# Transformer decoder layer with local, self and cross attention and gated MLP

A Trainium2 kernel in raw Bass, and a series of changes to it. Each change is traced through the code, then its result is given.

The kernel runs a decoder layer over 16 batches as a software pipeline of five phases, `local`, `project`, `rowmax`, `attend` and `tail`, with lags 0 to 4. Every engine calls `pipeline` with its own steps, so all follow the same order of iterations and slots: an unrolled start, a `Fori` loop with three iterations per trip, and an unrolled end. The sync engine issues the DMAs, the tensor engine fills PSUM banks, and the scalar and vector engines evacuate them and, with gpsimd, combine the results. Inputs and attention stacks rotate through three buffers chosen by `offset % NBUF`, while `parts_dram`, `shift_t` and `o_sb` exist once. Explicit semaphores order the engines and the DMAs, with thresholds that `Batch.count` derives from the batch number and a fixed number of increments per batch.

## The inputs

The reference program's inputs, by name, type and shape:

~~~text
x: float32 [16, 256, 128]
ctx_512: float32 [16, 64, 64]
L0_attn_wq: float32 [128, 128]
L0_attn_bq: float32 [128]
L0_attn_wk: float32 [128, 128]
L0_attn_bk: float32 [128]
L0_attn_wv: float32 [128, 128]
L0_attn_bv: float32 [128]
L0_attn_wo: float32 [128, 128]
L0_attn_bo: float32 [128]
L0_xattn_Wk: float32 [128, 128]
L0_xattn_bk: float32 [128]
L0_xattn_Wq: float32 [128, 128]
L0_xattn_bq: float32 [128]
L0_xattn_Wv: float32 [128, 128]
L0_xattn_bv: float32 [128]
L0_xattn_Wck: float32 [64, 128]
L0_xattn_bck: float32 [128]
L0_xattn_Wcq: float32 [128, 128]
L0_xattn_bcq: float32 [128]
L0_xattn_Wcv: float32 [64, 128]
L0_xattn_bcv: float32 [128]
L0_xattn_Wp: float32 [128, 128]
L0_xattn_bp: float32 [128]
L0_ffn_w_gate: int32 [384, 128]
L0_ffn_w_up: int32 [384, 128]
L0_ffn_w_down: int32 [128, 384]
~~~

## The kernel

This version passes the check below. Parts that the changes do not touch are left out, as marked.

~~~python
import concourse.bass as bass
from concourse import mybir
from contextlib import ExitStack
B, S, E, H, D = 16, 256, 128, 16, 8
SC, CC, HID = 64, 64, 384
P = 128
NT = S // P
PAIRS = H // 2
TERMS = 6
ROWS = 2 * D * TERMS
KROWS = ROWS + 4
WIN = 5
CAND = WIN + 1
SCALE = float(D) ** -0.5
EPS = 1e-5
NEG = -1e9
NBUF = 3
LAG = {"local": 0, "project": 1, "rowmax": 2, "attend": 3, "tail": 4}
SLOTS = [
    ["local.load", "tail.self0", "project.qk", "attend.0", "rowmax.0"],
    ["tail.cross", "project.v", "attend.1", "rowmax.1"],
    ["tail.self1", "project.parts", "attend.2", "rowmax.2", "local.qkv"],
# ... lines 23 to 25 left out
    ["tail.x2t", "attend.6", "rowmax.6", "local.probs", "local.spread0"],
    ["tail.up0", "attend.7", "pv.self2", "rowmax.7", "local.spread1"],
    ["tail.up1", "rowmax.shift", "local.spread2", "local.context"],
    ["tail.up2", "pv.self3", "local.out"],
    ["tail.down", "pv.cross1", "local.norm1"],
    ["tail.norm3", "local.x1t"],
]
STEP_PHASE = {"pv": "attend"}
class Batch:
    def __init__(self, loop, offset):
        self.loop, self.offset, self.buf = loop, offset, offset % NBUF
    def count(self, each, add):
        value = self.offset * each + add
        return value if self.loop is None else self.loop * (NBUF * each) + value
    def index(self):
        return self.count(1, 0)
def wait(eng, sem, batch, each=1, add=None):
    value = batch.count(each, each if add is None else add)
    if isinstance(value, int) and value <= 0:
        return
    eng.wait_ge(sem, value)
def wait_all(eng, met, batch, *waits):
    for sem, each, add in waits:
        value = batch.count(each, add)
        if isinstance(value, int) and value <= 0:
            continue
        eng.wait_ge(sem, value)
        eng.sem_inc(met, 1)
def pipeline(eng, steps):
    def iteration(loop, n):
        for slot in SLOTS:
            for name in slot:
                phase, _, arg = name.partition(".")
                k = n - LAG[STEP_PHASE.get(phase, phase)]
                if loop is None and not 0 <= k < B:
                    continue
                if name in steps:
                    steps[name](Batch(loop, k))
                elif phase in steps:
                    steps[phase](Batch(loop, k), arg)
    first = max(LAG.values()) + 1
    full = (B - first) // NBUF * NBUF
    for n in range(first):
        iteration(None, n)
    with eng.Fori(0, full // NBUF) as i:
        for r in range(NBUF):
            iteration(i, first + r)
    for n in range(first + full, B + first - 1):
        iteration(None, n)
def decoder_layer(nc, x, xt, ctxt, w1, w2, wck, wcv, bias_cols, bias_rows, wgu, wd, k_f32, k_bias, k_spread, k_bf16, k_rows, out):
    f32, bf16, i32 = mybir.dt.float32, mybir.dt.bfloat16, mybir.dt.int32
    ALU, ACT = mybir.AluOpType, mybir.ActivationFunctionType
    X = mybir.AxisListType.X
    QC = 2 * S
    COLS = QC + S + SC
    parts_dram = nc.dram_tensor("parts_dram", [P, TERMS, COLS], bf16).ap()
    stack = ExitStack()
    with stack:
        def sb(name, shape, dt=f32):
            return stack.enter_context(nc.sbuf_tensor(name, shape, dt))
        def ps(name, shape=(P, 512)):
            return stack.enter_context(nc.psum_tensor(name, list(shape), f32))
        def sem(name):
            return stack.enter_context(nc.semaphore(name))
        w1_sb = sb("w1_sb", [P, 4, E])
        w2_sb = sb("w2_sb", [P, 5, E])
        wck_sb = sb("wck_sb", [CC, E])
        wcv_sb = sb("wcv_sb", [CC, E])
        wgu_int = sb("wgu_int", [P, 2 * HID], i32)
# ... lines 95 to 164 left out
        RING, CRING = 8, 4
# ... lines 166 to 171 left out
        y_c = sb("y_c", [P, NT * PAIRS, 2 * D])
        y = sb("y", [P, NT, E])
        yt = sb("yt", [P, S])
        res2 = sb("res2", [P, NT, E])
        x2 = sb("x2", [P, NT, E])
        x2t = sb("x2t", [P, S])
        th = sb("th", [P, 3, S])
        ga = sb("ga", [P, 3, S])
        hid = sb("hid", [P, 3, S])
        res3 = sb("res3", [P, NT, E])
        o_sb = sb("o_sb", [P, NT, E])
        stats = [sb(f"stats{i}", [P, NT, 6]) for i in range(3)]
        mv = [sb(f"mv{i}", [P, NT, 2]) for i in range(3)]
        veps = [sb(f"veps{i}", [P, NT]) for i in range(3)]
        rstd = [sb(f"rstd{i}", [P, NT]) for i in range(3)]
        bank_x = [ps("bank_x0"), ps("bank_x1")]
        bank_m = [ps("bank_m0"), ps("bank_m1")]
        bank_s = [ps("bank_s0"), ps("bank_s1")]
        bank_v = ps("bank_v")
        bank_t = ps("bank_t")
        weights_loaded = sem("weights_loaded")
        sp_met, dve_met = sem("sp_met"), sem("dve_met")
        stacks_set = sem("stacks_set")
        pads_set = sem("pads_set")
        weights_ready = sem("weights_ready")
        zeros_set, bv_made = sem("zeros_set"), sem("bv_made")
        bv_ready = sem("bv_ready")
        bp_made = sem("bp_made")
        bp_ready = sem("bp_ready")
        x_loaded = sem("x_loaded")
        xb_ready = sem("xb_ready")
        local_filled = sem("local_filled")
        qk1_ready, v1_ready, prod_ready, heads0_ready = map(sem, ("qk1_ready", "v1_ready", "prod_ready", "heads0_ready"))
        lsc_step = sem("lsc_step")
        lneg_ready, r0max_ready, lexp_ready, r0exp_ready = map(sem, ("lneg_ready", "r0max_ready", "lexp_ready", "r0exp_ready"))
        r0_step = sem("r0_step")
        r0num_ready, r0rec_ready, lden_ready, lrec_ready = map(sem, ("r0num_ready", "r0rec_ready", "lden_ready", "lrec_ready"))
        probs_ready, probs_t_ready = sem("probs_ready"), sem("probs_t_ready")
        pv_ready, pvsum_ready, pvall_ready = sem("pv_ready"), sem("pvsum_ready"), sem("pvall_ready")
        acc_step = sem("acc_step")
        lctx_made, lctx_ready = sem("lctx_made"), sem("lctx_ready")
        res_ready = [sem(f"res_ready{i}") for i in range(3)]
        stats_ready = [sem(f"stats_ready{i}") for i in range(3)]
# ... lines 215 to 237 left out
        WEIGHTS = 14 * 16
        STACK_INIT = 6 * 16
        UNITS_L, UNITS_P, UNITS_M, UNITS_S, UNITS_T = 10, 4, 17, 20, 10
        block = stack.enter_context(nc.Block())
        @block.sync
        def _(sp):
            for dst, src in (
                (w1_sb[:, :, :], w1), (w2_sb[:, :, :], w2), (wck_sb[:, :], wck), (wcv_sb[:, :], wcv),
                (wgu_int[:, :], wgu), (wd_int[:, :, :], wd), (cols[:, :], bias_cols),
                (rows[:, 0, :], bias_rows[0:1, :].broadcast_to([P, E])),
                (rows[:, 1, :], bias_rows[1:2, :].broadcast_to([P, E])),
                (consts[:, :], k_f32), (cand_bias[:, :], k_bias[:, 0:CAND * NT * H]),
                (row0_bias[:, :], k_bias[:, CAND * NT * H:]), (spread[:, :, :], k_spread),
                (const16[:, :], k_bf16),
            ):
                sp.dma_start(dst, src).then_inc(weights_loaded, 16)
            for b in range(NBUF):
                sp.dma_start(k_st[:, b, :, :, :].rearrange("r p v t -> r p (v t)"),
                             k_rows[:, 0:2 * S].unsqueeze(1).broadcast_to([KROWS, PAIRS, 2 * S])).then_inc(stacks_set, 16)
                sp.dma_start(kc_st[:, b, :, :],
                             k_rows[:, 2 * S:].unsqueeze(1).broadcast_to([KROWS, PAIRS, 2 * SC])).then_inc(stacks_set, 16)
            def load(batch):
                b = batch.buf
                k = batch.index() if batch.loop is None else sp.snap(batch.index(), min_val=0, max_val=B - 1)
                wait_all(sp, sp_met, batch, (x_loaded, 64, 0),
                         (project_filled, UNITS_P, -2 * UNITS_P))
                one = bass.ds(k, 1)
                sp.dma_start(xt_sb[:, b, :], xt[one, :, :].rearrange("a c t -> (a c) t")).then_inc(x_loaded, 16)
                sp.dma_start(x_sb[:, b, :, :], x[one, :, :].rearrange("a (i p) c -> (a p) i c", p=P)).then_inc(x_loaded, 16)
                for half in range(2):
                    sp.dma_start(ctxt_sb[:, b, half * SC:(half + 1) * SC],
                                 ctxt[one, :, :].rearrange("a c t -> (a c) t")).then_inc(x_loaded, 16)
            def parts_out(batch):
                wait_all(sp, sp_met, batch,
                         (stacks_loaded, 96, 0),
                         (hi_ready, 4, 4), (mid_ready, 1, 1), (lo_ready, 1, 1))
                one_part = lambda part, n, c0, c1: parts[:, part, c0:c1].unsqueeze(1).broadcast_to([P, n, c1 - c0])
                sp.dma_start(parts_dram[:, 0:3, 0:QC], one_part(0, 3, 0, QC)).then_inc(parts_written, 16)
                sp.dma_start(parts_dram[:, 3:5, 0:QC], one_part(1, 2, 0, QC)).then_inc(parts_written, 16)
                sp.dma_start(parts_dram[:, 5:6, 0:QC], one_part(2, 1, 0, QC)).then_inc(parts_written, 16)
                sp.dma_start(parts_dram[:, 0:3, QC:COLS], parts[:, 0:3, QC:COLS]).then_inc(parts_written, 16)
                sp.dma_start(parts_dram[:, 3:5, QC:COLS], parts[:, 0:2, QC:COLS]).then_inc(parts_written, 16)
                sp.dma_start(parts_dram[:, 5:6, QC:COLS], one_part(0, 1, QC, COLS)).then_inc(parts_written, 16)
            def parts_in(batch):
                wait_all(sp, sp_met, batch, (parts_written, 96, 96),
                         (scores_filled, UNITS_S, -2 * UNITS_S))
                if batch.loop is None and batch.offset < NBUF:
                    sp.wait_ge(stacks_set, STACK_INIT)
                b = batch.buf
                by_head = parts_dram.rearrange("(p two d) s t -> two (d s) p t", two=2, d=D)
                for par in range(2):
                    r = slice(par * ROWS // 2, (par + 1) * ROWS // 2)
                    sp.dma_start(k_st[r, b, :, par, :], by_head[par][:, :, QC:QC + S]).then_inc(stacks_loaded, 16)
                    sp.dma_start(q_st[r, b, :, :], by_head[par][:, :, 0:QC]).then_inc(stacks_loaded, 16)
                    sp.dma_start(kc_st[r, b, :, par * SC:(par + 1) * SC],
                                 by_head[par][:, :, QC + S:COLS]).then_inc(stacks_loaded, 16)
            def shift_in(batch):
                wait_all(sp, sp_met, batch, (shift_t_ready, 1, 1), (shift_loaded, 16, 0),
                         (scores_filled, UNITS_S, -2 * UNITS_S))
                sp.dma_start(q_st[ROWS:KROWS, batch.buf, :, :].rearrange("r p (x t) -> r (p x) t", t=P),
                             shift_t[:, :]).then_inc(shift_loaded, 16)
            def store(batch):
                k = batch.index() if batch.loop is None else sp.snap(batch.index(), min_val=0, max_val=B - 1)
                wait_all(sp, sp_met, batch, (out_ready, 1, 1), (out_stored, 16, 0))
                sp.dma_start(out[bass.ds(k, 1), :, :].rearrange("a (i p) c -> (a p) i c", p=P),
                             o_sb[:, :, :]).then_inc(out_stored, 16)
            pipeline(sp, {
                "local.load": load,
                "project.parts": lambda batch: (parts_out(batch), parts_in(batch)),
                "rowmax.shift": shift_in,
                "tail.norm3": store,
            })
            sp.wait_ge(out_stored, 16 * B)
        @block.tensor
        def _(pe):
            mm = nc.tensor.matmul
            pe.wait_ge(weights_loaded, WEIGHTS)
            pe.wait_ge(bv_ready, 1)
            mm(bank_t[:, 0:E], bv_wide[:, :], w2_sb[:, 4, :], start=True, stop=True).then_inc(bp_made, 1)
            pe.wait_ge(weights_ready, 2)
            pe.wait_ge(bp_ready, 1)
            def claim_local(batch, u):
                sem_, each, add = [(v_ready, 2, -1), (v_ready, 2, 0), (qk1_ready, 2, 2), (v1_ready, 1, 1), (r0_step, 4, 1),
                                   (probs_t_ready, 1, 1), (pv_ready, 2, 1), (pv_ready, 2, 2), (acc_step, 2, 2),
                                   (pvall_ready, 1, 1)][u]
                wait(pe, sem_, batch, each, add)
                return bank_x[u % 2]
            def claim_project(batch, u):
                sem_, each, add = [(res_ready[0], 1, 1), (x1t_ready, 1, 1), (rest_ready, 4, 2), (rest_ready, 4, 4)][u]
                wait(pe, sem_, batch, each, add)
                return bank_x[u % 2]
            def local_qkv(batch):
                b = batch.buf
                wait(pe, x_loaded, batch, 64)
                bank = claim_local(batch, 0)
                mm(bank[:, 0:S], w1_sb[:, 0, :], xt_sb[:, b, :], start=True, stop=True)
                mm(bank[:, S:2 * S], w1_sb[:, 1, :], xt_sb[:, b, :], start=True, stop=True).then_inc(local_filled, 1)
                bank = claim_local(batch, 1)
                mm(bank[:, 0:S], w1_sb[:, 2, :], xt_sb[:, b, :], start=True, stop=True).then_inc(local_filled, 1)
# ... lines 337 to 349 left out
            def local_spread0(batch):
                bank = claim_local(batch, 3)
                wait(pe, probs_ready, batch)
                nrow = (CAND + 1) * H
                nc.tensor.transpose(bank[0:nrow, 0:P], probs[:, 0, :, :].rearrange("p c h -> p (c h)"), ident)
                nc.tensor.transpose(bank[0:nrow, P:2 * P], probs[:, 1, :, :].rearrange("p c h -> p (c h)"),
                                    ident).then_inc(local_filled, 1)
            def spread_one(batch, u, cands):
                bank = claim_local(batch, u)
                if u == 4:
                    wait(pe, probs_t_ready, batch)
                for j, c in enumerate(cands):
                    last = mm(bank[:, j * S:(j + 1) * S], spread[:, c, :], probs_t[:, :], start=True, stop=True)
                last.then_inc(local_filled, 1)
            def local_out(batch):
                bank = claim_local(batch, 8)
                wait(pe, lctx_ready, batch)
                mm(bank[:, 0:E], lctx[:, 0:P], w1_sb[:, 3, :], start=True, stop=True)
                mm(bank[:, E:2 * E], lctx[:, P:2 * P], w1_sb[:, 3, :], start=True, stop=True).then_inc(local_filled, 1)
            def local_x1t(batch):
                bank = claim_local(batch, 9)
                wait(pe, x1_ready, batch)
                nc.tensor.transpose(bank[:, 0:P], x1[:, batch.buf, 0, :], ident)
                nc.tensor.transpose(bank[:, P:2 * P], x1[:, batch.buf, 1, :], ident).then_inc(local_filled, 1)
            def project_qk(batch):
                b = batch.buf
                bank = claim_project(batch, 0)
                wait(pe, x1t_ready, batch)
                mm(bank[:, 0:S], w2_sb[:, 0, :], x1t[:, b, :], start=True, stop=True)
                mm(bank[:, S:2 * S], w2_sb[:, 3, :], x1t[:, b, :], start=True, stop=True).then_inc(project_filled, 1)
                bank = claim_project(batch, 1)
                mm(bank[:, 0:S], w2_sb[:, 1, :], x1t[:, b, :], start=True, stop=True)
                mm(bank[:, S:S + SC], wck_sb[:, :], ctxt_sb[:, b, 0:SC], start=True, stop=True).then_inc(project_filled, 1)
            def project_v(batch):
                b = batch.buf
                bank = claim_project(batch, 2)
                mm(bank[:, 0:E], x1t[:, b, 0:P], w2_sb[:, 2, :], start=True, stop=True)
                mm(bank[:, E:2 * E], x1t[:, b, P:2 * P], w2_sb[:, 2, :], start=True, stop=True).then_inc(project_filled, 1)
                bank = claim_project(batch, 3)
                mm(bank[:, 0:E], ctxt_sb[:, b, :], wcv_sb[:, :], start=True, stop=True).then_inc(project_filled, 1)
            def rowmax_pair(batch, arg):
                if arg == "shift":
# ... lines 392 to 397 left out
                if pair == 0:
                    wait(pe, stacks_loaded, batch, 96)
                if pair == 0:
                    wait(pe, shift_t_ready, batch, 1, 0)
                else:
                    wait(pe, rowmax_read[0], batch, 8, pair)
# ... lines 404 to 412 left out
                for t in range(NT):
                    last = mm(bank[:, 2 * P + t * P:2 * P + (t + 1) * P], q_st[0:ROWS, b, pair, S + t * P:S + (t + 1) * P],
                              kc_st[0:ROWS, b, pair, :], start=True, stop=True)
                last.then_inc(rowmax_filled, 1)
            def attend_pair(batch, arg):
                pair, b = int(arg), batch.buf
                if pair == 0:
                    wait(pe, stacks_loaded, batch, 96)
                    wait(pe, shift_loaded, batch, 16)
                units = [pair * 2 + pair // 2, pair * 2 + pair // 2 + 1]
                for v, u in enumerate(units):
                    wait(pe, exp_done, batch, UNITS_S, u - 1)
                    bank = bank_s[u % 2]
                    mm(bank[:, 0:S], k_st[0:KROWS, b, pair, v, 0:P], q_st[0:KROWS, b, pair, 0:S],
# ... lines 427 to 430 left out
                    mm(diag, ident16, causal_k.unsqueeze(1).broadcast_to([P, 2, P]), start=False, stop=True,
                       skip_group_check=True).then_inc(scores_filled, 1)
                if pair % 2 == 1:
                    u = units[1] + 1
                    wait(pe, exp_done, batch, UNITS_S, u - 1)
                    for j, pr in enumerate((pair - 1, pair)):
                        last = mm(bank_s[u % 2][:, j * S:(j + 1) * S], kc_st[0:KROWS, b, pr, :], q_st[0:KROWS, b, pr, S:2 * S],
                                  start=True, stop=True)
                    last.then_inc(scores_filled, 1)
            PV_ORDER = ["self0", "cross0", "self1", "self2", "self3", "cross1"]
            def pv(batch, arg):
# ... lines 442 to 446 left out
                if arg.startswith("self"):
                    wait(pe, exp_done, batch, UNITS_S, 5 * g + 4)
                    for j in range(4):
                        h = 4 * g + j
# ... lines 451 to 456 left out
                else:
                    wait(pe, exp_done, batch, UNITS_S, 10 * g + 10)
                    for j in range(4):
                        pr = 4 * g + j
# ... lines 461 to 463 left out
            def claim_tail(batch, u):
                sem_, each, add = [(res_ready[2], 1, 0), (ys_ready, 2, 1), (yc_ready, 1, 1), (ys_ready, 2, 2), (yt_ready, 1, 1),
                                   (res_ready[1], 1, 1), (x2t_ready, 1, 1), (hid_ready, 3, 1), (hid_ready, 3, 2),
                                   (hid_ready, 3, 3)][u]
                wait(pe, sem_, batch, each, add)
            def tail_self(batch, t, u):
                claim_tail(batch, u)
                if u == 0:
                    wait(pe, pv_emptied, batch, 6)
                for g in range(4):
                    last = nc.tensor.transpose(bank_t[:, g * P:(g + 1) * P], y_t[:, g, t * P:(t + 1) * P], ident)
                last.then_inc(tail_filled, 1)
            def tail_cross(batch):
                claim_tail(batch, 1)
                for t in range(NT):
                    for g in range(2):
                        last = nc.tensor.transpose(bank_t[:, (t * 2 + g) * P:(t * 2 + g + 1) * P],
                                                   y_t[:, 4 + g, t * P:(t + 1) * P], ident)
                last.then_inc(tail_filled, 1)
            def transpose_tail(batch, u, src):
                claim_tail(batch, u)
                for t in range(NT):
                    last = nc.tensor.transpose(bank_t[:, t * P:(t + 1) * P], src[:, t, :], ident)
                last.then_inc(tail_filled, 1)
            def tail_y(batch):
                wait(pe, y_ready, batch)
                transpose_tail(batch, 3, y)
            def tail_proj(batch):
                claim_tail(batch, 4)
                for t in range(NT):
                    last = mm(bank_t[:, t * E:(t + 1) * E], yt[:, t * P:(t + 1) * P], w2_sb[:, 4, :], start=True, stop=True)
                last.then_inc(tail_filled, 1)
            def tail_x2t(batch):
                wait(pe, x2_ready, batch)
                transpose_tail(batch, 5, x2)
            def tail_up(batch, i):
                claim_tail(batch, 6 + i)
                mm(bank_t[:, 0:S], wgu_sb[:, i * P:(i + 1) * P], x2t[:, :], start=True, stop=True)
                mm(bank_t[:, S:2 * S], wgu_sb[:, HID + i * P:HID + (i + 1) * P], x2t[:, :], start=True,
                   stop=True).then_inc(tail_filled, 1)
            def tail_down(batch):
                claim_tail(batch, 9)
                for t in range(NT):
                    for c in range(3):
                        last = mm(bank_t[:, t * E:(t + 1) * E], hid[:, c, t * P:(t + 1) * P], wd_sb[:, c, :],
                                  start=(c == 0), stop=(c == 2))
                last.then_inc(tail_filled, 1)
            pipeline(pe, {
                "local.qkv": local_qkv,
# ... lines 513 to 535 left out
        def _(act):
            A = nc.scalar.activation
            act.wait_ge(weights_loaded, WEIGHTS)
            act.wait_ge(pads_set, 7)
            def local_qkv(batch):
# ... lines 541 to 546 left out
            def local_exp(batch):
                wait(act, lneg_ready, batch)
                A(lexp[:, :, :], lneg[:, :, :], ACT.Exp, scale=-1.0).then_inc(lexp_ready, 1)
                wait(act, r0max_ready, batch)
                A(r0exp[:, :], r0v[:, :], ACT.Exp, bias=r0max[:, :], accum_out=r0sum[:, :]).then_inc(r0exp_ready, 1)
            def local_spread0(batch):
                wait(act, local_filled, batch, UNITS_L, 4)
                A(probs_t[:, :], bank_x[1][0:(CAND + 1) * H, 0:S], ACT.Identity).then_inc(probs_t_ready, 1)
            def local_x1t(batch):
                wait(act, local_filled, batch, UNITS_L, 10)
                A(x1t[:, batch.buf, :], bank_x[1][:, 0:S], ACT.Identity).then_inc(x1t_ready, 1)
            def project_qk(batch):
                wait(act, parts_written, batch, 96, 0)
                wait(act, project_filled, batch, UNITS_P, 1)
                A(parts[:, 0, 0:S], bank_x[0][:, 0:S], ACT.Identity, bias=cols[:, 3:4]).then_inc(hi_ready, 1)
                A(parts[:, 0, S:QC], bank_x[0][:, S:2 * S], ACT.Identity, bias=cols[:, 5:6]).then_inc(hi_ready, 1)
                wait(act, project_filled, batch, UNITS_P, 2)
                A(parts[:, 0, QC:QC + S], bank_x[1][:, 0:S], ACT.Identity, bias=cols[:, 4:5]).then_inc(hi_ready, 1)
                A(parts[:, 0, QC + S:COLS], bank_x[1][:, S:S + SC], ACT.Identity, bias=cols[:, 6:7]).then_inc(hi_ready, 1)
            def project_v(batch):
                b = batch.buf
                wait(act, pv_filled, batch, 6, -12)
                wait(act, project_filled, batch, UNITS_P, 3)
                A(v_sb[:, b, :, :, 0:D], bank_x[0][:, 0:2 * E].rearrange("p (t h d) -> p t h d", t=NT, d=D),
                  ACT.Identity).then_inc(v_ready, 1)
                wait(act, project_filled, batch, UNITS_P, 4)
                heads = bank_x[1][:, 0:E].rearrange("p (q two d) -> p q two d", two=2, d=D)
                A(vc_sb[0:SC, b, :, 0:D], heads[0:SC, :, 0, :], ACT.Identity)
                A(vc_sb[SC:2 * SC, b, :, D + 1:2 * D + 1], heads[SC:2 * SC, :, 1, :], ACT.Identity
                  ).then_inc(v_ready, 1)
            def project_parts(batch):
                wait(act, rest_ready, batch, 4)
                A(parts[:, 1, :], rest[:, :], ACT.Identity).then_inc(mid_ready, 1)
            def attend_pair(batch, arg):
                pair = int(arg)
                units = [pair * 2 + pair // 2, pair * 2 + pair // 2 + 1]
                for v, u in enumerate(units):
                    h = 2 * pair + v
                    if h % 4 == 0:
                        wait(act, pv_filled, batch, 6, [-2, 0 - 1, 1, 3][h // 4])
                    wait(act, scores_filled, batch, UNITS_S, u + 1)
                    A(p_self[:, h % RING, :], bank_s[u % 2][:, 0:3 * P], ACT.Exp, scale=SCALE).then_inc(exp_done, 1)
                if pair % 2 == 1:
                    u = units[1] + 1
                    c = pair // 2
                    if c % 2 == 0:
                        wait(act, pv_filled, batch, 6, [-4, 0][c // 2])
                    wait(act, scores_filled, batch, UNITS_S, u + 1)
                    A(p_cross[:, c % CRING, :, :].rearrange("p a q -> p (a q)"), bank_s[u % 2][:, :], ACT.Exp,
                      scale=SCALE).then_inc(exp_done, 1)
            PV_ORDER = ["self0", "cross0", "self1", "self2", "self3", "cross1"]
            def pv(batch, arg):
                u = PV_ORDER.index(arg)
                g = int(arg[-1]) + (4 if arg.startswith("cross") else 0)
                wait(act, pv_filled, batch, 6, u + 1)
                A(y_t[:, g, :], bank_v[:, 0:S], ACT.Identity).then_inc(pv_emptied, 1)
            def tail_y(batch):
                wait(act, tail_filled, batch, UNITS_T, 4)
                A(yt[:, :], bank_t[:, 0:S], ACT.Identity).then_inc(yt_ready, 1)
            def tail_x2t(batch):
                wait(act, tail_filled, batch, UNITS_T, 6)
                A(x2t[:, :], bank_t[:, 0:S], ACT.Identity).then_inc(x2t_ready, 1)
            def tail_up(batch, i):
                wait(act, tail_filled, batch, UNITS_T, 7 + i)
                A(th[:, i, :], bank_t[:, 0:S], ACT.Tanh, scale=0.5).then_inc(tanh_ready, 1)
# ... lines 612 to 628 left out
        def _(dve):
            V = nc.vector
            V.memset(k1[:, :], 0.0).then_inc(pads_set, 1)
            V.memset(v1[:, :], 0.0).then_inc(pads_set, 1)
            V.memset(v_sb[:, :, :, :, :], 0.0).then_inc(zeros_set, 1)
            V.memset(vc_sb[:, :, :, :], 0.0).then_inc(zeros_set, 1)
            V.memset(small[:, 0:2], EPS).then_inc(pads_set, 1)
            V.memset(small[:, 2:4], -0.5).then_inc(pads_set, 1)
            dve.wait_ge(zeros_set, 2)
            V.memset(v_sb[:, :, :, :, D:D + 1], 1.0).then_inc(pads_set, 1)
            V.memset(vc_sb[0:SC, :, :, D:D + 1], 1.0).then_inc(pads_set, 1)
            V.memset(vc_sb[SC:2 * SC, :, :, 2 * D + 1:2 * D + 2], 1.0).then_inc(pads_set, 1)
            dve.wait_ge(weights_loaded, WEIGHTS)
            V.tensor_scalar(wgu_sb[:, :], wgu_int[:, :], 1.0 / 127.0, None, ALU.mult).then_inc(weights_ready, 1)
            V.tensor_scalar(wd_sb[:, :, :], wd_int[:, :, :], 1.0 / 127.0, None, ALU.mult).then_inc(weights_ready, 1)
            V.tensor_tensor(bv_both[:, :], cols[:, 7:8], cols[:, 8:9], ALU.add).then_inc(bv_made, 1)
            dve.wait_ge(bv_made, 1)
            V.tensor_copy(bv_wide[:, :], bv_both[:, 0:1].broadcast_to([P, P])).then_inc(bv_ready, 1)
            dve.wait_ge(bp_made, 1)
            V.tensor_tensor(bp_eff[:, :], bank_t[:, 0:E], rows[:, 1, :], ALU.add).then_inc(bp_ready, 1)
            def bn(batch, which, res):
                wait(dve, res_ready[which], batch)
                for t in range(NT):
                    V.bn_stats(stats[which][:, t, :], res[:, t, :]).then_inc(stats_ready[which], 1)
                wait_all(dve, dve_met, batch, (stats_ready[which], NT, NT))
                for t in range(NT):
                    V.bn_aggr(mv[which][:, t, :], stats[which][:, t, :]).then_inc(mv_ready[which], 1)
            def normalise(batch, which, res, dst, done):
                wait(dve, rstd_ready[which], batch)
                for t in range(NT):
                    last = V.tensor_scalar(dst[:, t, :], res[:, t, :], mv[which][:, t, 0:1], rstd[which][:, t:t + 1],
                                           ALU.subtract, ALU.mult)
                last.then_inc(done, 1)
            def local_products(batch):
                wait(dve, qk1_ready, batch, 2)
                V.tensor_scalar(k0_heads[:, :], head_of, k1[:, 2:3], None, ALU.mult).then_inc(heads0_ready, 1)
                V.tensor_scalar(q0_heads[:, :], same_head, q1[:, 0:1], None, ALU.mult).then_inc(heads0_ready, 1)
            def local_scores(batch):
                wait(dve, local_filled, batch, UNITS_L, 3)
                flat = lambda t: t[:, :, :].rearrange("p c x -> p (c x)")
                n = CAND * NT * H
                V.scalar_tensor_tensor(flat(lsc), bank_x[0][:, 0:n], SCALE, cand_bias[:, :], ALU.mult, ALU.add
                                       ).then_inc(lsc_step, 1)
                V.scalar_tensor_tensor(r0s[:, :], bank_x[0][:, S:2 * S], SCALE, row0_bias[:, :], ALU.mult, ALU.add
                                       ).then_inc(r0_step, 1)
                wait(dve, lsc_step, batch, 6, 1)
                V.tensor_reduce(lmax[:, :], lsc[:, :, :].rearrange("p c x -> p x c"), X, ALU.max).then_inc(lsc_step, 1)
                wait(dve, r0_step, batch, 4, 1)
                V.tensor_scalar(r0g[:, :], r0s[:, :], 0.0, NEG, ALU.is_lt, ALU.mult).then_inc(r0_step, 1)
                wait(dve, lsc_step, batch, 6, 2)
                V.tensor_scalar(lmax[:, :], lmax[:, :], 0.0, None, ALU.max).then_inc(lsc_step, 1)
                wait(dve, r0_step, batch, 4, 2)
                V.scalar_tensor_tensor(r0v[:, :], r0s[:, :], 0.0, r0g[:, :], ALU.max, ALU.add).then_inc(r0_step, 1)
                wait(dve, lsc_step, batch, 6, 3)
                V.tensor_tensor(lneg[:, :, :], lmax[:, :].unsqueeze(1).broadcast_to([P, CAND, NT * H]), lsc[:, :, :],
                                ALU.subtract).then_inc(lneg_ready, 1)
                wait(dve, r0_step, batch, 4, 3)
                V.tensor_reduce(r0max[:, :], r0v[:, :], X, ALU.max, negate=True).then_inc(r0max_ready, 1)
            def local_probs(batch):
                wait(dve, lexp_ready, batch)
# ... lines 689 to 696 left out
                wait(dve, lsc_step, batch, 6, 5)
                V.tensor_scalar(lnone[:, :], lsum[:, :], 0.0, None, ALU.is_equal).then_inc(lsc_step, 1)
                V.reciprocal(r0rec[:, :], r0sum[:, :]).then_inc(r0rec_ready, 1)
                wait(dve, lsc_step, batch, 6, 6)
# ... lines 701 to 707 left out
                V.tensor_tensor(probs[:, :, CAND, :], lnone[:, :].rearrange("p (t h) -> p t h", t=NT),
                                lrec[:, :].rearrange("p (t h) -> p t h", t=NT), ALU.mult).then_inc(probs_ready, 1)
            def window(first, n):
                return bass.AP(v1[:, :].tensor, first, [[S + WIN - 1, P], [1, n], [1, S]])
            def local_spread1(batch):
                for u, first, dst in ((5, 0, pv01), (6, 2, pv23)):
                    wait(dve, local_filled, batch, UNITS_L, u)
                    V.tensor_tensor(dst[:, :, :], bank_x[(u - 1) % 2][:, :].rearrange("p (a t) -> p a t", a=2),
                                    window(first, 2), ALU.mult).then_inc(pv_ready, 1)
            def local_spread2(batch):
                wait(dve, local_filled, batch, UNITS_L, 7)
# ... lines 719 to 734 left out
            def local_out(batch):
                wait(dve, local_filled, batch, UNITS_L, 9)
                wait(dve, xb_ready, batch)
                V.tensor_tensor(res1[:, :, :], bank_x[0][:, 0:2 * E].rearrange("p (t c) -> p t c", t=NT), xb[:, :, :],
                                ALU.add).then_inc(res_ready[0], 1)
                bn(batch, 0, res1)
            def local_norm1(batch):
                wait(dve, x1res_ready, batch, 1, -2)
                normalise(batch, 0, res1, x1[:, batch.buf], x1_ready)
            def project_qk(batch):
                wait(dve, lo_ready, batch, 1, 0)
                for n, (bank, c0, w, bias, at) in enumerate(((0, 0, S, 3, 0), (0, S, S, 5, S), (1, 0, S, 4, QC),
                                                             (1, S, SC, 6, QC + S))):
                    wait(dve, hi_ready, batch, 4, [2, 2, 4, 4][n])
                    V.scalar_tensor_tensor(rest[:, at:at + w], bank_x[bank][:, c0:c0 + w], cols[:, bias:bias + 1],
                                           parts[:, 0, at:at + w], ALU.add, ALU.subtract).then_inc(rest_ready, 1)
            def rowmax_pair(batch, arg):
                if arg == "shift":
# ... lines 753 to 755 left out
                    for v in range(2):
                        m = rmax[:, :, :, :].rearrange("p t k (q v) -> p v q k t", v=2)[:, v]
                        V.tensor_scalar(shift[:, 0, v], m, -1.0, None, ALU.mult).then_inc(shift_hi_ready, 1)
                    wait(dve, shift_hi_ready, batch, 2)
                    for v in range(2):
                        m = rmax[:, :, :, :].rearrange("p t k (q v) -> p v q k t", v=2)[:, v]
                        V.tensor_tensor(rneg[:, v], m, shift[:, 0, v], ALU.add).then_inc(rneg_ready, 1)
                    wait(dve, rneg_ready, batch, 2)
                    V.tensor_scalar(shift[:, 1], rneg[:, :], -1.0, None, ALU.mult).then_inc(shift_ready, 1)
                    wait(dve, rowmax_filled, batch, UNITS_M)
                    wait(dve, shift_loaded, batch, 16, 0)
                    V.tensor_copy(shift_t[:, :], bank_m[0][:, 0:P // 2].bitcast(bf16)).then_inc(shift_t_ready, 1)
                    return
                pair = int(arg)
# ... lines 770 to 775 left out
                V.tensor_reduce(rmax[:, :, 1, h], bank_m[1][:, 2 * P:4 * P].rearrange("p (t v k) -> p t v k", t=NT, v=2), X,
                                ALU.max).then_inc(rowmax_read[1], 1)
            def tail_self(batch, t):
                wait(dve, tail_filled, batch, UNITS_T, 1 if t == 0 else 3)
                heads = bank_t[:, :].rearrange("p (h c) -> p h c", c=32)
                V.reciprocal(rec_s[:, t, :], heads[:, :, D]).then_inc(rec_step, 1)
                wait(dve, rec_step, batch, 3, 1 if t == 0 else 3)
                V.tensor_tensor(y_s[:, t, :].rearrange("p (h d) -> p h d", d=D), heads[:, :, 0:D],
                                rec_s[:, t, :].unsqueeze(2).broadcast_to([P, H, D]), ALU.mult).then_inc(ys_ready, 1)
            def tail_cross(batch):
# ... lines 786 to 790 left out
                V.tensor_tensor(y_c[:, :, :].rearrange("p q (v d) -> p q v d", v=2), pairs[:, :, :, 0:D],
                                rec_c[:, :, :].unsqueeze(3).broadcast_to([P, NT * PAIRS, 2, D]), ALU.mult).then_inc(yc_ready, 1)
            def tail_norm(batch, which, unit, skip, res):
                wait(dve, tail_filled, batch, UNITS_T, unit)
                if which == 1:
                    wait(dve, x1res_ready, batch)
                V.tensor_tensor(res[:, :, :], bank_t[:, 0:2 * E].rearrange("p (t c) -> p t c", t=NT), skip, ALU.add
                                ).then_inc(res_ready[which], 1)
                bn(batch, which, res)
            def tail_up(batch, i):
                wait(dve, tanh_ready, batch, 3, i + 1)
                V.scalar_tensor_tensor(ga[:, i, :], th[:, i, :], 1.0, bank_t[:, 0:S], ALU.add, ALU.mult).then_inc(gate_ready, 1)
                wait(dve, gate_ready, batch, 3, i + 1)
                V.scalar_tensor_tensor(hid[:, i, :], ga[:, i, :], 0.5, bank_t[:, S:2 * S], ALU.mult, ALU.mult
                                       ).then_inc(hid_ready, 1)
            def tail_norm3(batch):
                wait(dve, out_stored, batch, 16, 0)
                normalise(batch, 2, res3, o_sb, out_ready)
            pipeline(dve, {
# ... lines 810 to 831 left out
        def _(pool):
            TT = nc.gpsimd.tensor_tensor
# ... lines 834 to 836 left out
            def rsqrt(batch, which):
                wait(pool, mv_ready[which], batch, NT)
                TT(veps[which][:, :], mv[which][:, :, 1], small[:, 0:2], ALU.add).then_inc(veps_ready[which], 1)
                wait(pool, veps_ready[which], batch)
                TT(rstd[which][:, :], veps[which][:, :], small[:, 2:4], ALU.pow).then_inc(rstd_ready[which], 1)
            def local_qkv(batch):
                wait(pool, x_loaded, batch, 64)
                TT(xb[:, :, :], x_sb[:, batch.buf, :, :], rows[:, 0, :].unsqueeze(1).broadcast_to([P, NT, E]), ALU.add
                   ).then_inc(xb_ready, 1)
            def local_products(batch):
                wait(pool, qk1_ready, batch, 2)
                TT(prod[:, :, :], bass.AP(k1[:, :].tensor, 0, [[S + WIN - 1, P], [1, WIN], [1, S]]),
                   q1[:, :].unsqueeze(1).broadcast_to([P, WIN, S]), ALU.mult).then_inc(prod_ready, 1)
            def local_context(batch):
                wait(pool, pv_ready, batch, 2)
                TT(pvsum[:, :, :], pv01[:, :, :], pv23[:, :, :], ALU.add).then_inc(pvsum_ready, 1)
                wait(pool, pvsum_ready, batch, 2, 1)
                TT(pvall[:, :], pvsum[:, 0, :], pvsum[:, 1, :], ALU.add).then_inc(pvsum_ready, 1)
            def project_parts(batch):
                wait(pool, mid_ready, batch)
                wait(pool, rest_ready, batch, 4)
                TT(parts[:, 2, :], rest[:, :], parts[:, 1, :], ALU.subtract).then_inc(lo_ready, 1)
            def rowmax(batch, arg):
                if arg == "0":
                    wait(pool, x1_ready, batch)
                    wait(pool, res_ready[1], batch, 1, -2)
                    TT(x1res[:, batch.buf, :, :], x1[:, batch.buf, :, :], bp_eff[:, :].unsqueeze(1).broadcast_to([P, NT, E]),
                       ALU.add).then_inc(x1res_ready, 1)
            def tail_y(batch):
                wait(pool, ys_ready, batch, 2)
                wait(pool, yc_ready, batch)
                TT(y[:, :, :].rearrange("p t c -> p (t c)"), y_s[:, :, :].rearrange("p t c -> p (t c)"),
                   y_c[:, :, :].rearrange("p q c -> p (q c)"), ALU.add).then_inc(y_ready, 1)
# ... lines 870 to 886 left out
    def pos_bias(diff):
        diff = diff.astype(np.float32)
        return (np.exp(np.float32(-0.5) * (diff / np.float32(2.0)) ** 2)
                + np.cos(np.float32(2.0 * np.pi) * diff / np.float32(401.0))).astype(np.float32)
# ... lines 891 to 912 left out
def kernel(**inputs):
# ... lines 914 to 937 left out
    args = {k: nc.dram_tensor(k, list(v.shape), mybir.dt.from_np(v.dtype), kind="ExternalInput").ap()
            for k, v in arrays.items()}
    out = nc.dram_tensor("out", [B, S, E], mybir.dt.float32, kind="ExternalOutput").ap()
# ... lines 941 to 944 left out
~~~

## The check

Each version is built for the chip and then run in the instruction-level simulator with its race detector on. The run must end, and the outputs must be finite and agree with the reference within bounds. A version can fail by a data race (a PSUM bank conflict among them), a semaphore race, a deadlock, NaN or inf, wrong values, a read of memory that it has not written, or a refusal by the build. The simulator fills memory that was never written with NaN and refuses most reads of bytes that still belong to an earlier tile.

## Change 1, to the kernel above

~~~diff
--- before.py
+++ after.py
@@ -44,13 +44,12 @@
     if isinstance(value, int) and value <= 0:
         return
     eng.wait_ge(sem, value)
-def wait_all(eng, met, batch, *waits):
-    for sem, each, add in waits:
-        value = batch.count(each, add)
-        if isinstance(value, int) and value <= 0:
-            continue
+def wait_all(eng, batch, *waits):
+    values = [(sem, batch.count(each, add)) for sem, each, add in waits]
+    values = [(sem, v) for sem, v in values if not (isinstance(v, int) and v <= 0)]
+    values = [(sem, v if isinstance(v, int) else eng.snap(v)) for sem, v in values]
+    for sem, value in values:
         eng.wait_ge(sem, value)
-        eng.sem_inc(met, 1)
 def pipeline(eng, steps):
     def iteration(loop, n):
         for slot in SLOTS:
@@ -63,14 +62,14 @@
                     steps[name](Batch(loop, k))
                 elif phase in steps:
                     steps[phase](Batch(loop, k), arg)
-    first = max(LAG.values()) + 1
-    full = (B - first) // NBUF * NBUF
-    for n in range(first):
+    last = max(LAG.values())
+    full = (B - last) // NBUF * NBUF
+    for n in range(last):
         iteration(None, n)
     with eng.Fori(0, full // NBUF) as i:
         for r in range(NBUF):
-            iteration(i, first + r)
-    for n in range(first + full, B + first - 1):
+            iteration(i, last + r)
+    for n in range(last + full, B + last):
         iteration(None, n)
 def decoder_layer(nc, x, xt, ctxt, w1, w2, wck, wcv, bias_cols, bias_rows, wgu, wd, k_f32, k_bias, k_spread, k_bf16, k_rows, out):
     f32, bf16, i32 = mybir.dt.float32, mybir.dt.bfloat16, mybir.dt.int32
@@ -190,7 +189,6 @@
         bank_v = ps("bank_v")
         bank_t = ps("bank_t")
         weights_loaded = sem("weights_loaded")
-        sp_met, dve_met = sem("sp_met"), sem("dve_met")
         stacks_set = sem("stacks_set")
         pads_set = sem("pads_set")
         weights_ready = sem("weights_ready")
@@ -259,8 +257,7 @@
             def load(batch):
                 b = batch.buf
                 k = batch.index() if batch.loop is None else sp.snap(batch.index(), min_val=0, max_val=B - 1)
-                wait_all(sp, sp_met, batch, (x_loaded, 64, 0),
-                         (project_filled, UNITS_P, -2 * UNITS_P))
+                wait(sp, project_filled, batch, UNITS_P, -2 * UNITS_P)
                 one = bass.ds(k, 1)
                 sp.dma_start(xt_sb[:, b, :], xt[one, :, :].rearrange("a c t -> (a c) t")).then_inc(x_loaded, 16)
                 sp.dma_start(x_sb[:, b, :, :], x[one, :, :].rearrange("a (i p) c -> (a p) i c", p=P)).then_inc(x_loaded, 16)
@@ -268,7 +265,7 @@
                     sp.dma_start(ctxt_sb[:, b, half * SC:(half + 1) * SC],
                                  ctxt[one, :, :].rearrange("a c t -> (a c) t")).then_inc(x_loaded, 16)
             def parts_out(batch):
-                wait_all(sp, sp_met, batch,
+                wait_all(sp, batch,
                          (stacks_loaded, 96, 0),
                          (hi_ready, 4, 4), (mid_ready, 1, 1), (lo_ready, 1, 1))
                 one_part = lambda part, n, c0, c1: parts[:, part, c0:c1].unsqueeze(1).broadcast_to([P, n, c1 - c0])
@@ -279,7 +276,7 @@
                 sp.dma_start(parts_dram[:, 3:5, QC:COLS], parts[:, 0:2, QC:COLS]).then_inc(parts_written, 16)
                 sp.dma_start(parts_dram[:, 5:6, QC:COLS], one_part(0, 1, QC, COLS)).then_inc(parts_written, 16)
             def parts_in(batch):
-                wait_all(sp, sp_met, batch, (parts_written, 96, 96),
+                wait_all(sp, batch, (parts_written, 96, 96),
                          (scores_filled, UNITS_S, -2 * UNITS_S))
                 if batch.loop is None and batch.offset < NBUF:
                     sp.wait_ge(stacks_set, STACK_INIT)
@@ -292,13 +289,13 @@
                     sp.dma_start(kc_st[r, b, :, par * SC:(par + 1) * SC],
                                  by_head[par][:, :, QC + S:COLS]).then_inc(stacks_loaded, 16)
             def shift_in(batch):
-                wait_all(sp, sp_met, batch, (shift_t_ready, 1, 1), (shift_loaded, 16, 0),
+                wait_all(sp, batch, (shift_t_ready, 1, 1), (shift_loaded, 16, 0),
                          (scores_filled, UNITS_S, -2 * UNITS_S))
                 sp.dma_start(q_st[ROWS:KROWS, batch.buf, :, :].rearrange("r p (x t) -> r (p x) t", t=P),
                              shift_t[:, :]).then_inc(shift_loaded, 16)
             def store(batch):
                 k = batch.index() if batch.loop is None else sp.snap(batch.index(), min_val=0, max_val=B - 1)
-                wait_all(sp, sp_met, batch, (out_ready, 1, 1), (out_stored, 16, 0))
+                wait_all(sp, batch, (out_ready, 1, 1), (out_stored, 16, 0))
                 sp.dma_start(out[bass.ds(k, 1), :, :].rearrange("a (i p) c -> (a p) i c", p=P),
                              o_sb[:, :, :]).then_inc(out_stored, 16)
             pipeline(sp, {
@@ -650,7 +647,8 @@
                 wait(dve, res_ready[which], batch)
                 for t in range(NT):
                     V.bn_stats(stats[which][:, t, :], res[:, t, :]).then_inc(stats_ready[which], 1)
-                wait_all(dve, dve_met, batch, (stats_ready[which], NT, NT))
+                dve.wait_ge(weights_loaded, WEIGHTS)
+                wait(dve, stats_ready[which], batch, NT)
                 for t in range(NT):
                     V.bn_aggr(mv[which][:, t, :], stats[which][:, t, :]).then_inc(mv_ready[which], 1)
             def normalise(batch, which, res, dst, done):
~~~

The change snaps values in `wait_all` and drops its increments, drops the `x_loaded` wait in `load`, rewrites the wait in `bn`, and starts the `pipeline` loop one iteration earlier. Two things are to be checked: whether each wait in `wait_all` holds at its own count inside the loop, and whether `x_loaded` reaching a batch's count means that batch's loads have all landed.

`wait_all` now snaps each loop-dependent count into a value of its own and then issues one `wait_ge` per semaphore. With `last` equal to 4, `rowmax` enters the loop at batch 2 and `tail` at batch 0. At r = 0 `shift_in` asks for 3+3i, 32+48i and 60i, and `store` for 1+3i and 48i. All stand before their DMA and advance by three batches a trip, so each holds at its own count.

`load` issues four DMAs that add 16 each to `x_loaded`. Its one wait asks `project_filled` for 4k-8, which is -4 for batch 1, and `wait` returns. At n = 0 the sync engine runs only `local.load`, and n = 1 opens with `local.load`, so eight DMAs are in flight on one semaphore.

`local_qkv` on the tensor engine waits for 64 and reads `xt_sb[:, b, :]` with b = 0. The Trainium skill, "DMA: Bandwidth & Descriptors", states that the up to 16 engines of a DMA finish independently. Eight engines through all eight DMAs make 64 while the other eight have delivered nothing, so batch 0 can be read half loaded.

Verdict: it fails with a semaphore race.

Result: the version failed with a semaphore race.

~~~text
SemaphoreRace: PE (I-381) waits for semaphore $109 x_loaded >= 64, which can be met by SP (I-72) (incremented it to 16), SP (I-73) (incremented it to 32), SP (I-74) (incremented it to 48), SP (I-75) (incremented it to 64) and also by SP (I-76) (incremented it to 80), SP (I-77) (incremented it to 96), SP (I-78) (incremented it to 112), SP (I-79) (incremented it to 128): on hardware the wait may pass after either.
~~~

## Change 2, to the kernel above

~~~diff
--- before.py
+++ after.py
@@ -63,14 +63,14 @@
                     steps[name](Batch(loop, k))
                 elif phase in steps:
                     steps[phase](Batch(loop, k), arg)
-    first = max(LAG.values()) + 1
-    full = (B - first) // NBUF * NBUF
-    for n in range(first):
+    last = max(LAG.values())
+    full = (B - last) // NBUF * NBUF
+    for n in range(last):
         iteration(None, n)
     with eng.Fori(0, full // NBUF) as i:
         for r in range(NBUF):
-            iteration(i, first + r)
-    for n in range(first + full, B + first - 1):
+            iteration(i, last + r)
+    for n in range(last + full, B + last):
         iteration(None, n)
 def decoder_layer(nc, x, xt, ctxt, w1, w2, wck, wcv, bias_cols, bias_rows, wgu, wd, k_f32, k_bias, k_spread, k_bf16, k_rows, out):
     f32, bf16, i32 = mybir.dt.float32, mybir.dt.bfloat16, mybir.dt.int32
@@ -259,8 +259,7 @@
             def load(batch):
                 b = batch.buf
                 k = batch.index() if batch.loop is None else sp.snap(batch.index(), min_val=0, max_val=B - 1)
-                wait_all(sp, sp_met, batch, (x_loaded, 64, 0),
-                         (project_filled, UNITS_P, -2 * UNITS_P))
+                wait(sp, project_filled, batch, UNITS_P, -2 * UNITS_P)
                 one = bass.ds(k, 1)
                 sp.dma_start(xt_sb[:, b, :], xt[one, :, :].rearrange("a c t -> (a c) t")).then_inc(x_loaded, 16)
                 sp.dma_start(x_sb[:, b, :, :], x[one, :, :].rearrange("a (i p) c -> (a p) i c", p=P)).then_inc(x_loaded, 16)
~~~

The change starts the loop in `pipeline` one iteration earlier, adding a trip, and makes `load` wait on `project_filled` alone, without `x_loaded`. Two things are to be checked: whether `x_loaded` reaching a batch's count means that all four of that batch's loads have landed, and whether every phase runs each batch once with the right buffer and wait counts from the loop's first trip.

`load` issues four DMAs, each with `.then_inc(x_loaded, 16)`, so a batch is worth 64. Its remaining wait asks `project_filled` for 4k-8. For batch 1 that is -4, an integer that `wait` skips. In iteration 0 the sync engine has only `local.load`, since the other phases have negative batches. Iteration 1 starts with `local.load`, so batch 1's four DMAs follow batch 0's with no wait between them.

`local_qkv` for batch 0 waits for `x_loaded` at 64 and then feeds `xt_sb[:, b, :]` to the array. The Trainium skill, "DMA: Bandwidth & Descriptors", says that in-flight DMAs sharing a semaphore can fill each other's count. Three of batch 0's DMAs, 15 engines of the fourth and one early completion from batch 1 already make 64, with the fourth still moving.

The loop itself holds: n = 0 to 3, then four trips over 4 to 15, then 16 to 19 give each phase batches 0 to 15 once. Adding 3i keeps `offset % NBUF`, and the tail's first `out_stored` count is 0. The tensor engine can still read batch 0 before it has landed.

Verdict: it fails with a semaphore race.

Result: the version failed with a semaphore race.

~~~text
SemaphoreRace: PE (I-451) waits for semaphore $111 x_loaded >= 64, which can be met by SP (I-72) (incremented it to 16), SP (I-73) (incremented it to 32), SP (I-74) (incremented it to 48), SP (I-75) (incremented it to 64) and also by SP (I-76) (incremented it to 80), SP (I-77) (incremented it to 96), SP (I-78) (incremented it to 112), SP (I-79) (incremented it to 128): on hardware the wait may pass after either.
~~~

## Change 3, to the kernel above

~~~diff
--- before.py
+++ after.py
@@ -297,9 +297,9 @@
                 sp.dma_start(q_st[ROWS:KROWS, batch.buf, :, :].rearrange("r p (x t) -> r (p x) t", t=P),
                              shift_t[:, :]).then_inc(shift_loaded, 16)
             def store(batch):
-                k = batch.index() if batch.loop is None else sp.snap(batch.index(), min_val=0, max_val=B - 1)
-                wait_all(sp, sp_met, batch, (out_ready, 1, 1), (out_stored, 16, 0))
-                sp.dma_start(out[bass.ds(k, 1), :, :].rearrange("a (i p) c -> (a p) i c", p=P),
+                wait(sp, out_ready, batch)
+                wait(sp, out_stored, batch, 16, 0)
+                sp.dma_start(out[bass.ds(batch.index(), 1), :, :].rearrange("a (i p) c -> (a p) i c", p=P),
                              o_sb[:, :, :]).then_inc(out_stored, 16)
             pipeline(sp, {
                 "local.load": load,
@@ -650,7 +650,8 @@
                 wait(dve, res_ready[which], batch)
                 for t in range(NT):
                     V.bn_stats(stats[which][:, t, :], res[:, t, :]).then_inc(stats_ready[which], 1)
-                wait_all(dve, dve_met, batch, (stats_ready[which], NT, NT))
+                wait(dve, stats_ready[which], batch, NT)
+                dve.wait_ge(weights_loaded, WEIGHTS)
                 for t in range(NT):
                     V.bn_aggr(mv[which][:, t, :], stats[which][:, t, :]).then_inc(mv_ready[which], 1)
             def normalise(batch, which, res, dst, done):
~~~

The change gives `store` two plain waits and an unsnapped `batch.index()`, and makes `bn` wait plainly on `stats_ready` and then on `weights_loaded`. Two things are to be checked: whether in the loop `store` reads `o_sb` only after both `out_ready` and `out_stored` reach their counts and addresses the right batch, and whether `bn_aggr` reads `stats` only after both `bn_stats` writes finish.

`store` has lag 4, so in the loop its batch is k = 1+r+3i with i from 0 to 2. `normalise` raises `out_ready` once per batch, on its last `tensor_scalar` into `o_sb`, and `wait(sp, out_ready, batch)` asks for k+1. `wait(sp, out_stored, batch, 16, 0)` asks for 16k, the total of all earlier stores. Both waits precede the DMA on the sync sequencer, so it starts with `o_sb` complete and no other store outstanding. `batch.index()` yields 1 to 9, inside the 16 batches of `out`, and i does not change within a trip.

In `bn` each of two `bn_stats` raises `stats_ready[which]` by 1 on completion. `wait(dve, stats_ready[which], batch, NT)` asks for 2(k+1), so both writes are visible; a same-engine read after a write on the vector engine needs a wait that covers the write or an explicit drain. The added `weights_loaded` wait asks for 14 times 16, a total that the vector engine has already awaited before the pipeline. It passes at once, and `bn_aggr` reads finished statistics.

Verdict: it passes the check.

Result: the version passed the check.

## Change 4, to the kernel above

~~~diff
--- before.py
+++ after.py
@@ -63,14 +63,14 @@
                     steps[name](Batch(loop, k))
                 elif phase in steps:
                     steps[phase](Batch(loop, k), arg)
-    first = max(LAG.values()) + 1
-    full = (B - first) // NBUF * NBUF
-    for n in range(first):
+    last = max(LAG.values())
+    full = (B - last) // NBUF * NBUF
+    for n in range(last):
         iteration(None, n)
     with eng.Fori(0, full // NBUF) as i:
         for r in range(NBUF):
-            iteration(i, first + r)
-    for n in range(first + full, B + first - 1):
+            iteration(i, last + r)
+    for n in range(last + full, B + last):
         iteration(None, n)
 def decoder_layer(nc, x, xt, ctxt, w1, w2, wck, wcv, bias_cols, bias_rows, wgu, wd, k_f32, k_bias, k_spread, k_bf16, k_rows, out):
     f32, bf16, i32 = mybir.dt.float32, mybir.dt.bfloat16, mybir.dt.int32
~~~

The change shortens the unrolled start of `pipeline` by one iteration, gives the `Fori` loop one more trip, and adjusts the unrolled end. Two things are to be checked: whether prologue, loop and epilogue together run every phase once for each batch with the buffer that `Batch` assigns, and whether waits computed in the loop, such as `out_stored` for the first batch, have correct counts on its first trip.

`pipeline` now unrolls n = 0 to 3, sets `full` to 12, loops four trips over n = 4 to 15, and unrolls 16 to 19. `local` covers batches 0 to 3 and then 4 to 15. `project` covers 0 to 2, 3 to 14 and 15; `rowmax` 0 to 1, 2 to 13 and 14 to 15; `attend` 0, 1 to 12 and 13 to 15; `tail` 0 to 11 and 12 to 15. Each runs every batch once, in the order n = 0 to 19 on every engine. A trip adds 3 to the batch, so `offset % NBUF` names the right buffer. The `stacks_set` wait still covers all three buffers, because `project` of batches 0 to 2 is unrolled.

On the first trip `store` of batch 0 asks for `out_ready` 1 and `out_stored` 0, and `tail_norm3` asks for `out_stored` 0. A fresh semaphore meets 0. Among the negative additions, `shift_in` gives 20·2-40 = 0, `parts_in` 20·3-40 = 20, `load` 4·4-8 = 8 and `project_v` 6·3-12 = 6. None falls below zero, so the thresholds match the batches.

Verdict: it passes the check.

Result: the version passed the check.
